# Rescheduling of the expert-weight staging and splitting across the pipeline steps, and of the bias-row transpose on the tensor engine

A Trainium2 kernel in raw Bass, reviewed for correctness before it was run.

## The reference

~~~python
import numpy as np
import jax
import jax.numpy as jnp
def _softmax(x, axis=-1):
    return jax.nn.softmax(x, axis=axis)
def _gelu(x):
    return jax.nn.gelu(x, approximate=True)
def _silu(x):
    return jax.nn.silu(x)
def _sigmoid(x):
    return jax.nn.sigmoid(x)
def _layernorm(x, axis=-1, eps=1e-05):
    m = jnp.mean(x, axis=axis, keepdims=True)
    v = jnp.var(x, axis=axis, keepdims=True)
    return (x - m) / jnp.sqrt(v + eps)
def _scatter_add(tgt, idx, src, axis=0):
    return tgt.at[idx].add(src)
def _segment_sum(src, seg, n):
    return jax.ops.segment_sum(src, seg, n)
kernel_name = 'mk_adj_ffn_d1_adj_r2_e3c1ee'
def setup_inputs(seed: int=0):
    np.random.seed(seed)
    _w = jnp.asarray
    def _rec_inputs():
        import jax
        import jax.numpy as jnp
        _gk = jax.random.key(seed)
        x = -0.0002928 + 1 * jax.random.normal(jax.random.fold_in(_gk, 1), (16, 512, 128), jnp.float32)
        _w = (1.0 + jnp.arange(512, dtype=jnp.float32)) ** (-0.5)
        _w = _w / _w.mean()
        _pij = jnp.clip(0.00390625 * _w[:, None] * _w[None, :], 0.0, 1.0)
        _a = jax.random.uniform(jax.random.fold_in(_gk, 2), (16, 512, 512)) < _pij
        _af = _a.astype(jnp.float32)
        _af = _af * jax.random.uniform(jax.random.fold_in(_gk, 3), (16, 512, 512), jnp.float32, 0.05, 0.999995)
        adj = _af
        return (x, adj)
    x, adj = _rec_inputs()
    def _L0_gnn_setup():
        import jax, jax.numpy as jnp
        import numpy as np
        B, N, D = (4, 2048, 128)
        DENSITY = 0.02
        key = jax.random.key(seed)
        kx, ka1, ka2, kwt, kbt, kwh, kth = jax.random.split(key, 7)
        x = jax.random.normal(kx, (B, N, D), dtype=jnp.float32)
        mask = jax.random.uniform(ka1, (B, N, N)) < DENSITY
        vals = jax.random.uniform(ka2, (B, N, N), dtype=jnp.float32)
        adj = jnp.where(mask, vals, 0.0).astype(jnp.float32)
        s = 0.02
        W_t = s * jax.random.normal(kwt, (D, D), dtype=jnp.float32)
        b_t = s * jax.random.normal(kbt, (D,), dtype=jnp.float32)
        W_h = s * jax.random.normal(kwh, (D, D), dtype=jnp.float32)
        theta = s * jax.random.normal(kth, (D, D), dtype=jnp.float32)
        return {'x': x, 'adj': adj, 'W_t': W_t, 'b_t': b_t, 'W_h': W_h, 'theta': theta}
    _L0_gnn_all = _L0_gnn_setup()
    _L0_gnn_in = {k: v for k, v in _L0_gnn_all.items() if k in ('W_t', 'b_t', 'W_h', 'theta')}
    del _L0_gnn_all
    def _L0_ffn_setup():
        import jax, jax.numpy as jnp
        import numpy as np
        B, S, D, F, E, K = (8, 1024, 128, 512, 8, 2)
        key = jax.random.key(seed)
        ks = jax.random.split(key, 10)
        s = 0.02
        return {'x': jax.random.normal(ks[0], (B, S, D), dtype=jnp.float32), 'Wr': jax.random.normal(ks[1], (D, E), dtype=jnp.float32) * s, 'W1s': jax.random.normal(ks[2], (D, F), dtype=jnp.float32) * s, 'b1s': jnp.zeros((F,), dtype=jnp.float32), 'W2s': jax.random.normal(ks[3], (F, D), dtype=jnp.float32) * s, 'b2s': jnp.zeros((D,), dtype=jnp.float32), 'W1p': jax.random.normal(ks[4], (E, D, F), dtype=jnp.float32) * s, 'b1p': jnp.zeros((E, F), dtype=jnp.float32), 'W2p': jax.random.normal(ks[5], (E, F, D), dtype=jnp.float32) * s, 'b2p': jnp.zeros((E, D), dtype=jnp.float32)}
    _L0_ffn_all = _L0_ffn_setup()
    _L0_ffn_in = {k: v for k, v in _L0_ffn_all.items() if k in ('Wr', 'W1s', 'b1s', 'W2s', 'b2s', 'W1p', 'b1p', 'W2p', 'b2p')}
    del _L0_ffn_all
    return {'x': x, 'adj': adj, 'L0_gnn_W_t': _L0_gnn_in['W_t'], 'L0_gnn_b_t': _L0_gnn_in['b_t'], 'L0_gnn_W_h': _L0_gnn_in['W_h'], 'L0_gnn_theta': _L0_gnn_in['theta'], 'L0_ffn_Wr': _L0_ffn_in['Wr'], 'L0_ffn_W1s': _L0_ffn_in['W1s'], 'L0_ffn_b1s': _L0_ffn_in['b1s'], 'L0_ffn_W2s': _L0_ffn_in['W2s'], 'L0_ffn_b2s': _L0_ffn_in['b2s'], 'L0_ffn_W1p': _L0_ffn_in['W1p'], 'L0_ffn_b1p': _L0_ffn_in['b1p'], 'L0_ffn_W2p': _L0_ffn_in['W2p'], 'L0_ffn_b2p': _L0_ffn_in['b2p']}
def reference(x, adj, L0_gnn_W_t, L0_gnn_b_t, L0_gnn_W_h, L0_gnn_theta, L0_ffn_Wr, L0_ffn_W1s, L0_ffn_b1s, L0_ffn_W2s, L0_ffn_b2s, L0_ffn_W1p, L0_ffn_b1p, L0_ffn_W2p, L0_ffn_b2p):
    import jax
    import jax.numpy as jnp
    def _L0_gnn_ref(x, adj, W_t, b_t, W_h, theta):
        import jax, jax.numpy as jnp
        import numpy as np
        B, N, D = (4, 2048, 128)
        DENSITY = 0.02
        in_degrees = jnp.sum(adj, axis=-1)
        norm = jnp.power(in_degrees + 1e-06, -0.5)[..., None]
        f_hom = jnp.einsum('bnd,de->bne', x, theta) * norm
        f_hom = jnp.einsum('bnm,bmd->bnd', adj, f_hom) * norm
        f_het = jnp.einsum('bnd,de->bne', x, W_h)
        gate = jax.nn.sigmoid(jnp.einsum('bnd,de->bne', x, W_t) + b_t)
        out = gate * f_hom + (1.0 - gate) * f_het
        return jax.nn.elu(out)
    def _L0_ffn_ref(x, Wr, W1s, b1s, W2s, b2s, W1p, b1p, W2p, b2p):
        import jax, jax.numpy as jnp
        import numpy as np
        B, S, D, F, E, K = (8, 1024, 128, 512, 8, 2)
        gelu = lambda t: jax.nn.gelu(t, approximate=False)
        shared = gelu(x @ W1s + b1s) @ W2s + b2s
        rw = jax.nn.softmax(x @ Wr, axis=-1)
        topw, topi = jax.lax.top_k(rw, K)
        topw = topw / jnp.sum(topw, axis=-1, keepdims=True)
        mask = jnp.sum(jax.nn.one_hot(topi, E, dtype=topw.dtype) * topw[..., None], axis=-2)
        h = gelu(jnp.einsum('bsd,edf->bsef', x, W1p) + b1p)
        priv = jnp.einsum('bsef,efd->bsed', h, W2p) + b2p
        routed = jnp.einsum('bsed,bse->bsd', priv, mask)
        return shared + routed
    x = x + _L0_gnn_ref(_layernorm(x, axis=-1), adj, L0_gnn_W_t, L0_gnn_b_t, L0_gnn_W_h, L0_gnn_theta)
    x = x + _L0_ffn_ref(_layernorm(x, axis=-1), L0_ffn_Wr, L0_ffn_W1s, L0_ffn_b1s, L0_ffn_W2s, L0_ffn_b2s, L0_ffn_W1p, L0_ffn_b1p, L0_ffn_W2p, L0_ffn_b2p)
    return x
_drawn_inputs = setup_inputs
def setup_inputs(seed=0):
    import zlib
    import numpy as np
    out = dict(_drawn_inputs(seed))
    spreads = {'L0_ffn_b1s': (0.0, 0.8),
     'L0_ffn_b2s': (0.0, 0.8),
     'L0_ffn_b1p': (0.0, 0.8),
     'L0_ffn_b2p': (0.0, 2.0)}
    factors = {'L0_gnn_b_t': 5.716,
     'L0_gnn_W_h': 8.0,
     'L0_ffn_Wr': 8.0,
     'L0_ffn_W1s': 8.0,
     'L0_ffn_W2s': 8.0,
     'L0_ffn_W1p': 8.0,
     'L0_ffn_W2p': 8.0}
    for name, (base, spread) in spreads.items():
        noise = np.random.default_rng([zlib.crc32(name.encode()), seed]).standard_normal(out[name].shape)
        drawn = base * np.exp(spread * noise) if base else spread * noise
        out[name] = jnp.asarray(drawn.astype(out[name].dtype))
    for name, factor in factors.items():
        out[name] = (out[name] * factor).astype(out[name].dtype)
    return out
~~~

## The kernel before

This version passed the check below.

Parts that the change does not touch are left out, as marked.

~~~python
from contextlib import ExitStack
import concourse.bass as bass
from concourse import mybir
ALU = mybir.AluOpType
ACT = mybir.ActivationFunctionType
AX = mybir.AxisListType
F32 = mybir.dt.float32
F16 = mybir.dt.float16
I32 = mybir.dt.int32
P = 128
WS = 64.0
BLK = 256
GROUP_BATCHES = (10, 6)
GROUPS = len(GROUP_BATCHES)
RING = 11
AHEAD = 6
EARLY = 6
ACC = 4
BIG = 1.0e30
LN_EPS, DEG_EPS = 1e-5, 1e-6
HET = 5
MIX_HOM, MIX_OUT, MIX_ELU, MIX_X2, MIX_STATS, MIX = 4, 5, 6, 7, 8, 9
R_MASK, R_GAP, R_RANK_READ, R_IDX, ROUTE = 12, 13, 16, 19, 22
def build(nc, x, adj, W_t, b_t, W_h, theta, Wr, W1s, b1s, W2s, b2s, W1p, b1p, W2p, b2p, out):
    NB, S, D = x.shape
    T = S // P
    F = W1s.shape[1]
    FC = F // P
    E = Wr.shape[1]
    assert D == P and S == 512 and F == 512 and E == 8 and NB == sum(GROUP_BATCHES) and NB % 2 == EARLY % 2 == 0
    FIRST = [sum(GROUP_BATCHES[:g]) for g in range(GROUPS + 1)]
    REG = NB * S + BLK
    NBLKS = [(2 * n * S - E) // BLK + E for n in GROUP_BATCHES]
    NBLKS = [n + n % 2 for n in NBLKS]
    BLK0 = [sum(NBLKS[:g]) for g in range(GROUPS + 1)]
    NK, MOST = sum(NBLKS), max(NBLKS)
    BG = max(GROUP_BATCHES)
    PADROW = E * REG
    MAXB = BG * S // BLK
    rows = nc.dram_tensor("expert_rows", (PADROW + BLK, 2 * D), F16, kind="Internal").ap()
    ys = [nc.dram_tensor(f"expert_out{g}", (NBLKS[g] * BLK, D), F32, kind="Internal").ap() for g in range(GROUPS)]
    xc_dram = nc.dram_tensor("xn2_t", (NB * P, 2 * S), F16, kind="Internal").ap()
    with ExitStack() as ctx:
        def sb(name, shape, dt=F32):
            return ctx.enter_context(nc.sbuf_tensor(name, shape, dt))
        def sem(name):
            return ctx.enter_context(nc.semaphore(name))
        def sem2(name):
            return [sem(name + "_even"), sem(name + "_odd")]
        ps = ctx.enter_context(nc.psum_tensor("ps", [P, 8, 512], F32))
        ident = sb("ident", [P, P])
        ident16 = sb("ident16", [P, P], F16)
        before = sb("before", [P, P], F16)
# ... lines 54 to 69 left out
        w2 = sb("w2", [P, E + 1, FC, 2, D], F16)
        b1_rows = sb("b1_rows", [P, P])
        b1 = sb("b1", [P, (E + 1) * FC])
        b2 = sb("b2", [P, E, D])
# ... lines 74 to 112 left out
        t_first = sb("t_first", [P, GROUPS + 1, E])
        t_cmp = sb("t_cmp", [P, E, MAXB])
        t_nblk = sb("t_nblk", [P, E])
        t_low = sb("t_low", [P, E, E])
        t_start = sb("t_start", [P, E])
        t_end = sb("t_end", [P, E])
        t_delta = sb("t_delta", [P, GROUPS, E])
        t_past_all = sb("t_past", [P, MOST, E])
        t_eraw_all = sb("t_eraw", [P, MOST])
        t_used_all = sb("t_used", [P, MOST])
        t_off_all = sb("t_off", [P, MOST])
        t_row_all = sb("t_row", [P, MOST])
        tab_e = sb("tab_e", [P, NK], I32)
        tab_four = sb("tab_four", [P, NK], I32)
        t_ef = sb("t_ef", [P, NK + 4])
        t_pair = sb("t_pair", [P, NK + 2])
        tab_row = sb("tab_row", [P, NK], I32)
        tab_pad = sb("tab_pad", [P, E], I32)
        y_prod_all = sb("y_prod", [P, BG * 2 * T, E])
        y_off_all = sb("y_off", [P, BG * 2 * T])
        y_idx = sb("y_idx", [P, GROUPS, BG * 2 * T], I32)
        h_sb = adj_sb
        h_hi = sb("h_hi", [P, 2, FC, 512], F16)
        h_lo = sb("h_lo", [P, 2, FC, 512], F16)
        deg_junk = h_hi[:, 0]
        rows_sb = sb("rows_sb", [P, 2, 2, 2 * D], F16)
        xb = sb("xb", [P, 2, 2, BLK], F16)
        y_sb = sb("y_sb", [P, 2, 2, D])
        y_half = sb("y_half", [P, 2, 2, D])
        xcb = sb("xcb", [P, 2, 2, S], F16)
        yg = work[:, 0:RING * 2 * T * D].rearrange("p (r j d) -> p r j d", r=RING, d=D)
        wb = sb("wb", [P, 2, 2 * T])
        acc = sb("acc", [P, ACC, T * D])
        const_in, bias_in, w_in = sem("const_in"), sem("bias_in"), sem2("w_in")
        const_made, w_high, w_low, setup_v = sem("const_made"), sem("w_high"), sem("w_low"), sem("setup_v")
        b1_turned, b1_out, pad_zeroed, empty_zeroed = sem("b1_turned"), sem("b1_out"), sem("pad_zeroed"), sem("empty_zeroed")
        x_in, adj_in, res_in = sem2("x_in"), sem2("adj_in"), sem2("res_in")
        x2_read, bt_cut = sem("x2_read"), sem("bt_cut")
        x2_saved, xc_saved, keep_saved, scattered = sem2("x2_saved"), sem2("xc_saved"), sem2("keep_saved"), sem2("scattered")
        stats1, eps1, rsq1, xn_done, deg_done = sem("stats1"), sem("eps1"), sem("rsq1"), sem("xn_done"), sem("deg_done")
        adj_turned, adj_out, xn_turned, xn_out = sem("adj_turned"), sem("adj_out"), sem("xn_turned"), sem("xn_out")
        proj_done, th_done, het_done, hom_done, mix, elu_min, elu_exp = (
            sem("proj_done"), sem("th_done"), sem("het_done"), sem("hom_done"), sem("mix"), sem("elu_min"), sem("elu_exp"))
        eps2, rsq2, xn2_done, high_done, low_done = sem("eps2"), sem("rsq2"), sem("xn2_done"), sem("high_done"), sem("low_done")
        xc_turned, xc_out, logits_done, gap_exp, rank_done, route, rows_go = (
            sem("xc_turned"), sem("xc_out"), sem("logits_done"), sem("gap_exp"), sem("rank_done"), sem("route"), sem("rows_go"))
        counted, count_done, pad_rows, tables, indices = sem("counted"), sem("count_done"), sem("pad_rows"), sem("tables"), sem("indices")
        rows_in, y_saved, rows_turned, xb_out = sem2("rows_in"), sem2("y_saved"), sem("rows_turned"), sem("xb_out")
        up_done, h_done, split_hi, split_done, down_done, y_part, y_done = (
            sem("up_done"), sem("h_done"), sem("split_hi"), sem("split_done"), sem("down_done"), sem("y_part"), sem("y_done"))
        xcb_in, out_saved, gathered = sem2("xcb_in"), [sem(f"out_saved{r}") for r in range(ACC)], [sem(f"gathered{r}") for r in range(RING)]
        sh_up, sh_h, sh_split, sh_down, sh_comb, sh_add, wb_done = (
            sem("sh_up"), sem("sh_h"), sem("sh_split"), sem("sh_down"), sem("sh_comb"), sem("sh_add"), sem("wb_done"))
        TABLES = 11
        def back(half, par, n):
            q = (par - n) % 2
            h = half + (par - n - q) // 2
            return 2 * h + q, h, q
        def known(b):
            return isinstance(b, int)
        def parts(b):
            return [not (known(b) and not 0 <= b - n < NB) for n in range(5)]
        def steps(eng, body):
            for half in (0, 1):
                body(half)
            with eng.Fori(2, NB // 2 - 1) as half:
                body(half)
            for half in range(NB // 2 - 1, NB // 2 + 2):
                body(half)
        def adds(i):
            half = GROUP_BATCHES[0] // 2
            if i < half:
                return range(2 * i, 2 * i + 2)
            return range(i + half, i + half + 1 if i < NB - EARLY - 1 else NB)
        def cut_in(step):
            first = 2 * (step - (NB - 1))
            return [n for n in (first, first + 1) if 0 <= n <= E and known(step)]
        def cut_order(n):
            return (n - 1) % (E + 1)
        block = ctx.enter_context(nc.Block())
        @block.sync
        def _(sp):
            def x_load(b, turn, p):
                if not (known(b) and b < 2):
                    sp.wait_ge(xn_done, b - 1)
                sp.dma_start(xin[:, p], x[bass.ds(b, 1)].rearrange("a (t p) d -> p (a t) d", p=P)).then_inc(x_in[p], 16)
            def adj_load(b, turn, p):
                if not (known(b) and b < 2):
                    sp.wait_ge(adj_turned, T * (b - 1))
                    sp.wait_ge(deg_done, b - 1)
                sp.dma_start(adj_sb[:, p], adj[bass.ds(b, 1)].rearrange("a (t p) m -> p (a t) m", p=P)).then_inc(adj_in[p], 16)
            def residual_load(b, turn, p):
                if not (known(b) and b < 2):
                    sp.wait_ge(xn2_done, b - 1)
                    sp.sem_inc(x2_read, 1)
                    sp.wait_ge(x2_saved[p], 16 * turn)
                sp.dma_start(x2[:, p], x[bass.ds(b, 1)].rearrange("a (t p) d -> p (a t) d", p=P)).then_inc(res_in[p], 16)
            def x2_save(b, turn, p):
                sp.wait_ge(mix, MIX * b + MIX_X2)
                sp.dma_start(x2_all[:, bass.ds(b, 1), :], x2[:, p].rearrange("p t d -> p (t d)")).then_inc(x2_saved[p], 16)
            def xc_save(b, turn, p):
                sp.wait_ge(xc_out, b + 1)
                sp.dma_start(xc_dram[bass.ds(b * P, P), :], xc[:, p].rearrange("p h s -> p (h s)")).then_inc(xc_saved[p], 16)
            def keep_save(b, turn, p):
                sp.wait_ge(route, ROUTE * (b + 1))
                sp.dma_start(keep[:, bass.ds(b, 1), :], kp[:, p]).then_inc(keep_saved[p], 16)
            def body(half):
                for par in range(2):
                    b = back(half, par, 0)[0]
                    s0, s1, s2, s3, s4 = parts(b)
                    ahead = parts(back(half, par, -1)[0])[0]
                    if ahead:
                        x_load(*back(half, par, -1))
                    if s1:
                        residual_load(*back(half, par, 1))
                    if s4:
                        keep_save(*back(half, par, 4))
                    if ahead:
                        adj_load(*back(half, par, -1))
                    if s3:
                        xc_save(*back(half, par, 3))
                    if s2:
                        x2_save(*back(half, par, 2))
                    if known(b):
                        for n in cut_in(b + 1):
                            weights_load(n)
                        if b >= NB:
                            xc_in(b - NB)
            def xc_in(b):
                sp.wait_ge(xc_saved[b % 2], 16 * (b // 2 + 1))
                if b >= 2:
                    sp.wait_ge(sh_up, FC * (b - 1))
                sp.dma_start(xcb[:, b % 2].rearrange("p h s -> p (h s)"), xc_dram[b * P:(b + 1) * P, :]).then_inc(xcb_in[b % 2], 16)
            def weights_load(n):
                e, q = cut_order(n), n % 2
                if n >= 2:
                    sp.wait_ge(w_low, n - 1)
                u, d = (W1p[e], W2p[e]) if e < E else (W1s, W2s)
                sp.dma_start(w_stage[:, q, 0, :], u).then_inc(w_in[q], 16)
                sp.dma_start(w_stage[:, q, 1, :].rearrange("p (c d) -> p c d", c=FC), d.rearrange("(c p) d -> p c d", p=P)).then_inc(w_in[q], 16)
            x_load(0, 0, 0)
            adj_load(0, 0, 0)
            for src, dst in ((W_t, w_gnn[:, 0:D]), (W_h, w_gnn[:, D:2 * D]), (theta, w_gnn[:, 2 * D:3 * D]), (Wr, wr_f[:])):
                sp.dma_start(dst, src).then_inc(const_in, 16)
            sp.dma_start(bt_row[:], b_t.rearrange("(a d) -> a d", a=1)).then_inc(const_in, 16)
            steps(sp, body)
            sp.wait_ge(pad_rows, 1)
            for e in range(E):
                row = sp.value_load(tab_pad[0:1, e:e + 1], min_val=0, max_val=PADROW - BLK)
                sp.dma_start(rows[bass.ds(row, BLK), :].rearrange("(s p) c -> p s c", p=P), zeros16[:]).then_inc(pad_zeroed, 16)
            sp.wait_ge(tables, TABLES * GROUPS + 2)
            sp.wait_ge(pad_zeroed, 16 * E)
            sp.wait_ge(empty_zeroed, 16)
            for q in range(2):
                sp.wait_ge(scattered[q], 16 * 2 * T * NB // 2)
            def block_in(k, q, first):
                row = sp.value_load(tab_row[0:1, bass.ds(k, 1)], min_val=0, max_val=PADROW)
                if not first:
                    sp.wait_ge(rows_turned, k - 1)
                sp.dma_start(rows_sb[:, q], rows[bass.ds(row, BLK), :].rearrange("(s p) c -> p s c", p=P)).then_inc(rows_in[q], 16)
            def block_out(g, n, q):
                sp.wait_ge(y_done, BLK0[g] + n + 1)
                sp.dma_start(ys[g][bass.ds(n * BLK, BLK), :].rearrange("(s p) d -> p s d", p=P), y_sb[:, q]).then_inc(y_saved[q], 16)
            for k in range(AHEAD):
                block_in(k, k % 2, k < 2)
                if k == 1:
                    for b in range(4, EARLY + 2):
                        xc_in(b)
            for g in range(GROUPS):
                tail = AHEAD if g == GROUPS - 1 else 0
                with sp.Fori(0, (NBLKS[g] - tail) // 2) as half:
                    for q in range(2):
                        block_in(BLK0[g] + 2 * half + q + AHEAD, q, False)
                        block_out(g, 2 * half + q, q)
                for n in range(NBLKS[g] - tail, NBLKS[g]):
                    block_out(g, n, n % 2)
            def out_to(b):
                sp.wait_ge(sh_add, 2 * T * (b + 1))
                sp.dma_start(out[b].rearrange("(t p) d -> p t d", p=P), acc[:, b % ACC].rearrange("p (t d) -> p t d", d=D)
                             ).then_inc(out_saved[b % ACC], 16)
            for i in range(NB - EARLY):
                if EARLY + i + 2 < NB:
                    xc_in(EARLY + i + 2)
                if i > 0:
                    for b in adds(i - 1):
                        out_to(b)
            for b in adds(NB - EARLY - 1):
                out_to(b)
            for r in range(ACC):
                sp.wait_ge(out_saved[r], 16 * len(range(r, NB, ACC)))
        @block.gpsimd
        def _(pool):
            pool.memset(zeros16[:], 0.0).then_inc(const_made, 1)
            pool.memset(b1_rows[:], 0.0).then_inc(const_made, 1)
            pool.wait_ge(const_made, 2)
            pool.dma_start(b1_rows[0:E * FC, :], b1p.rearrange("e (c p) -> (e c) p", p=P)).then_inc(bias_in, 16)
            pool.dma_start(b1_rows[E * FC:(E + 1) * FC, :], b1s.rearrange("(c p) -> c p", p=P)).then_inc(bias_in, 16)
            pool.dma_start(b2[:], b2p.rearrange("(a e) d -> a e d", a=1).to_broadcast([P, E, D])).then_inc(bias_in, 16)
            pool.dma_start(b2s_bc[:], b2s.rearrange("(a d) -> a d", a=1).to_broadcast([P, D])).then_inc(bias_in, 16)
            pool.dma_start(rows[PADROW:PADROW + BLK, :].rearrange("(s p) c -> p s c", p=P), zeros16[:]).then_inc(empty_zeroed, 16)
            pool.memset(ident[:], 0.0).then_inc(const_made, 1)
            pool.memset(before[:], 1.0).then_inc(const_made, 1)
            pool.memset(ones16[:], 1.0).then_inc(const_made, 1)
            pool.memset(mhalf[:], -0.5).then_inc(const_made, 1)
            pool.memset(eps[:, :, 0:1], LN_EPS).then_inc(const_made, 1)
            pool.memset(eps[:, :, 1:2], DEG_EPS).then_inc(const_made, 1)
            pool.iota(iota_e[:], [[0, T], [1, E]], base=0, channel_multiplier=0, allow_small_or_imprecise_dtypes=True).then_inc(const_made, 1)
            pool.wait_ge(const_made, 9)
            pool.affine_select(out=ident[:], in_=ident[:], compare_op=ALU.not_equal, fill=1.0, base=0,
                               pattern=[[-1, P]], channel_multiplier=1).then_inc(const_made, 1)
            pool.affine_select(out=before[:], in_=before[:], compare_op=ALU.is_gt, fill=0.0, base=0,
                               pattern=[[1, P]], channel_multiplier=-1).then_inc(const_made, 1)
            pool.wait_ge(const_made, 11)
            pool.tensor_copy(ident16[:], ident[:]).then_inc(const_made, 1)
            pool.iota(blk_iota[:], [[1, MOST]], base=0, channel_multiplier=0, allow_small_or_imprecise_dtypes=True).then_inc(const_made, 1)
            pool.iota(cap_iota[:], [[BLK, MAXB]], base=0, channel_multiplier=0, allow_small_or_imprecise_dtypes=True).then_inc(const_made, 1)
            pool.iota(reg_base[:], [[REG, E]], base=0, channel_multiplier=0, allow_small_or_imprecise_dtypes=True).then_inc(const_made, 1)
            pool.memset(prefix[:], 0.0).then_inc(const_made, 1)
            pool.memset(lower[:], 0.0).then_inc(const_made, 1)
            pool.wait_ge(const_made, 17)
# ... lines 333 to 381 left out
        def _(act):
# ... lines 383 to 434 left out
            def xc_to_sbuf(half, par):
# ... lines 436 to 439 left out
                act.activation(xc[:, p].rearrange("p h s -> p (h s)"), ps[:, 6].bitcast(F16), ACT.Copy).then_inc(xc_out, 1)
            def shared_gelu(b, q, first):
                for c in range(FC):
                    act.wait_ge(sh_up, FC * b + c + 1)
                    if c == 0 and not first:
                        act.wait_ge(sh_split, b - 1)
                        act.wait_ge(sh_down, b - 1)
# ... lines 447 to 454 left out
            def body(half):
                for par in range(2):
# ... lines 457 to 482 left out
                    if s1:
                        messages(half, par, (0, 1, 2, 3))
                    for n in cut_in(b):
                        cut_high(n)
                    if known(b) and b == 0:
                        act.wait_ge(b1_turned, 1)
                        act.activation(b1[:], ps[:, 6, 0:(E + 1) * FC], ACT.Copy).then_inc(b1_out, 1)
                    if known(b) and b == NB + 3:
# ... lines 491 to 495 left out
            act.wait_ge(sh_split, EARLY)
            def gelu(k, q, first):
                e = act.value_load(tab_e[0:1, bass.ds(k, 1)], min_val=0, max_val=E - 1)
                if not first:
                    act.wait_ge(split_done, k - 1)
                for c in range(FC):
# ... lines 502 to 505 left out
                    if c % 2:
                        last.then_inc(h_done, 1)
            def xb_to_sbuf(k, q, first):
                act.wait_ge(rows_turned, k + 1)
                if not first:
                    act.wait_ge(up_done, 2 * (k - 1))
                act.activation(xb[:, q].rearrange("p h s -> p (h s)"), ps[:, 6 + q].bitcast(F16)[:, 0:2 * BLK], ACT.Copy).then_inc(xb_out, 1)
# ... lines 513 to 528 left out
        def _(dve):
# ... lines 530 to 741 left out
            def body(half):
                for par in range(2):
# ... lines 744 to 755 left out
                    choose(half, par, s1, s2, s3)
                    for n in cut_in(b):
                        cut_low(n)
                    if known(b) and b == NB + 3:
# ... lines 760 to 762 left out
            def cut_router_weights():
                dve.wait_ge(const_in, 16 * 5)
                dve.wait_ge(bias_in, 16 * 4)
                dve.tensor_scalar(wr16[:, 0], wr_f[:], WS, None, ALU.mult).then_inc(setup_v, 1)
                dve.tensor_tensor(b2[:], b2[:], b2s_bc[:].unsqueeze(1).to_broadcast([P, E, D]), ALU.add).then_inc(setup_v, 1)
# ... lines 768 to 821 left out
            def add_up(b):
# ... lines 823 to 830 left out
                for k in range(2):
                    if k == 1:
                        dve.wait_ge(sh_add, 2 * T * b + T)
                    for t in range(T):
                        a = total[:, t * D:(t + 1) * D]
                        dve.scalar_tensor_tensor(out=a, in0=yg[:, r, k * T + t], scalar=wb[:, q, k * T + t:k * T + t + 1],
                                                 in1=a if k else x2_all[:, b, t * D:(t + 1) * D],
                                                 op0=ALU.mult, op1=ALU.add).then_inc(sh_add, 1)
            for q in range(2):
# ... lines 840 to 871 left out
            dve.wait_ge(sh_down, EARLY)
            def split(k, q, first):
                dve.wait_ge(h_done, 2 * (k + 1))
                if not first:
                    dve.wait_ge(down_done, k - 1)
                dve.tensor_copy(h_hi[:, q, :, 0:BLK], h_sb[:, q, :, 0:BLK]).then_inc(split_hi, 1)
                dve.wait_ge(split_hi, k + 1)
                dve.tensor_tensor(h_lo[:, q, :, 0:BLK], h_sb[:, q, :, 0:BLK], h_hi[:, q, :, 0:BLK], ALU.subtract).then_inc(split_done, 1)
            def y_to_sbuf(k, turn, q, first):
                e = dve.value_load(tab_e[0:1, bass.ds(k, 1)], min_val=0, max_val=E - 1)
                dve.wait_ge(down_done, k + 1)
                if not first:
                    dve.wait_ge(y_saved[q], 16 * turn)
                o = ps[:, 4 + q].rearrange("p (s h d) -> p s h d", s=2, h=2)
# ... lines 886 to 911 left out
        def _(pe):
            def turn_adj(half, par, n, j):
# ... lines 914 to 918 left out
                for t in range(T):
                    last = pe.transpose(ps[:, j % 2, t * P:(t + 1) * P], adj_sb[:, p, t, j * P:(j + 1) * P], ident[:])
                last.then_inc(adj_turned, 1)
            def turn_xn(half, par):
# ... lines 923 to 926 left out
                for t in range(T):
                    last = pe.transpose(ps[:, 2, t * P:(t + 1) * P], xn[:, t], ident[:])
                last.then_inc(xn_turned, 1)
            def turn_xc(half, par):
                b, turn, p = back(half, par, 3)
                pe.wait_ge(low_done, b + 1)
                if known(b) and b == 0:
                    pe.wait_ge(b1_out, 1)
                else:
                    pe.wait_ge(xc_out, b)
                for h in range(2):
                    for t in range(T):
                        last = pe.transpose(ps[:, 6].bitcast(F16)[:, h * S + t * P:h * S + (t + 1) * P], xr[:, p, t, h], ident16[:])
                last.then_inc(xc_turned, 1)
            def project(half, par, tiles):
                b, turn, p = back(half, par, 1)
                pe.wait_ge(xn_out, b + 1)
                for t in tiles:
                    if not (known(b) and b == 0 and t < 2):
                        tb, tt = (b, t - 2) if t >= 2 else (b - 1, t + 2)
                        pe.wait_ge(het_done, HET * tb + tt + 1)
                    lhs = xn_t[:, t * P:(t + 1) * P]
                    pe.matmul(ps[:, 3 + t % 2, 0:3 * D], lhs, w_gnn[:], start=True, stop=False)
                    pe.matmul(ps[:, 3 + t % 2, 0:D], ones16[0:1, :], bt16[:, 0], start=False, stop=False)
                    pe.matmul(ps[:, 3 + t % 2, 0:D], ones16[0:1, :], bt16[:, 1], start=False, stop=True).then_inc(proj_done, 1)
            def logits(half, par):
                b, turn, p = back(half, par, 3)
                pe.wait_ge(xc_out, b + 1)
                if known(b) and b == 0:
                    pe.wait_ge(setup_v, 3)
                else:
                    pe.wait_ge(route, ROUTE * (b - 1) + R_RANK_READ)
                for t in range(T):
                    o = ps[:, 7, t * E:(t + 1) * E]
                    hi, lo = (xc[:, p, h, t * P:(t + 1) * P] for h in range(2))
                    pe.matmul(o, hi, wr16[:, 0], start=True, stop=False)
                    pe.matmul(o, hi, wr16[:, 1], start=False, stop=False)
                    last = pe.matmul(o, lo, wr16[:, 0], start=False, stop=True)
                last.then_inc(logits_done, 1)
            def homophily(half, par):
                b, turn, p = back(half, par, 2)
                pe.wait_ge(adj_out, T * (b + 1))
                pe.wait_ge(th_done, T * (b + 1))
                if not (known(b) and b == 0):
                    pe.wait_ge(mix, MIX * (b - 1) + MIX_HOM)
                for t in range(T):
                    for j in range(T):
                        last = pe.matmul(ps[:, 5, t * D:(t + 1) * D], adj_t[:, j, t * P:(t + 1) * P], f_sb[:, j],
                                         start=(j == 0), stop=(j == T - 1))
                last.then_inc(hom_done, 1)
            def rank(half, par):
                b, turn, p = back(half, par, 3)
                pe.wait_ge(route, ROUTE * b + R_MASK)
                def o(t):
                    return ps[:, 7, 64 + t * E:64 + T * E]
                pe.matmul(o(0), before[:], r_mask[:, p].rearrange("p t e -> p (t e)"), start=True, stop=False)
                for t in range(T - 1):
                    for u in range(t + 1, T):
                        pe.matmul(ps[:, 7, 64 + u * E:64 + (u + 1) * E], ones16[:], r_mask[:, p, t], start=False, stop=False)
                for u in range(T):
                    last = pe.matmul(ps[:, 7, 64 + u * E:64 + (u + 1) * E], ones16[:], prefix[:, p], start=False, stop=(u == T - 1))
                last.then_inc(rank_done, 1)
            def body(half):
                for par in range(2):
                    b = back(half, par, 0)[0]
                    s0, s1, s2, s3, s4 = parts(b)
                    if s2:
                        homophily(half, par)
                    if s1:
                        turn_xn(half, par)
                    if s3:
                        turn_xc(half, par)
                    if s1:
                        turn_adj(half, par, 1, 2)
                        turn_adj(half, par, 1, 3)
                    if s3:
                        logits(half, par)
                    if s1:
                        project(half, par, (0, 1))
                    if s0:
                        turn_adj(half, par, 0, 0)
                    if s1:
                        project(half, par, (2, 3))
                    if s0:
                        turn_adj(half, par, 0, 1)
                    if s3:
                        rank(half, par)
                    if known(b) and b == NB + 1:
                        pe.wait_ge(w_low, 1)
                        shared_up(0, 0, 0, True)
                    if known(b) and b == NB + 2:
                        shared_up(1, 1, 0, False)
            def shared_up(b, q, turn, first):
                pe.wait_ge(xcb_in[q], 16 * (turn + 1))
                for c in range(FC):
                    if not first:
                        pe.wait_ge(sh_h, FC * (b - 1) + c + 1)
                    hi, lo = (w1[:, E, h, c * P:(c + 1) * P] for h in range(2))
                    pe.matmul(ps[:, c], hi, xcb[:, q, 0], start=True, stop=False)
                    pe.matmul(ps[:, c], hi, xcb[:, q, 1], start=False, stop=False)
                    pe.matmul(ps[:, c], lo, xcb[:, q, 0], start=False, stop=True).then_inc(sh_up, 1)
            def shared_down(b, q, first):
                pe.wait_ge(sh_split, b + 1)
                if not first:
                    pe.wait_ge(sh_comb, b - 1)
                for t in range(T):
                    o = ps[:, 4 + q, t * D:(t + 1) * D]
                    for c in range(FC):
                        hh, hl = h_hi[:, q, c, t * P:(t + 1) * P], h_lo[:, q, c, t * P:(t + 1) * P]
                        pe.matmul(o, hh, w2[:, E, c, 0], start=(c == 0), stop=False)
                        pe.matmul(o, hh, w2[:, E, c, 1], start=False, stop=False)
                        last = pe.matmul(o, hl, w2[:, E, c, 0], start=False, stop=(c == FC - 1))
                last.then_inc(sh_down, 1)
            pe.wait_ge(const_made, 12)
            pe.wait_ge(const_in, 16 * 5)
            pe.wait_ge(bt_cut, 2)
            pe.wait_ge(bias_in, 16 * 4)
            pe.transpose(ps[:, 6, 0:P], b1_rows[:], ident[:]).then_inc(b1_turned, 1)
            steps(pe, body)
            pe.wait_ge(counted, 3)
            last = pe.matmul(ps[:, 7, 128:128 + GROUPS * E], ones16[:], t_own[:].rearrange("p g e -> p (g e)"), start=True, stop=True)
            last.then_inc(count_done, 1)
            for b in range(EARLY):
                shared_down(b, b % 2, b < 2)
                if b + 2 < EARLY:
                    shared_up(b + 2, b % 2, b // 2 + 1, False)
            pe.wait_ge(tables, TABLES * GROUPS + 2)
            pe.wait_ge(w_low, E + 1)
            pe.wait_ge(sh_h, FC * EARLY)
            pe.wait_ge(sh_comb, EARLY)
            def expert(k):
                return pe.value_load(tab_e[0:1, bass.ds(k, 1)], min_val=0, max_val=E - 1)
            def turn_rows(k, turn, q, first):
                pe.wait_ge(rows_in[q], 16 * (turn + 1))
                if not first:
                    pe.wait_ge(xb_out, k - 1)
                for h in range(2):
                    for t in range(BLK // P):
                        last = pe.transpose(ps[:, 6 + q].bitcast(F16)[:, h * BLK + t * P:h * BLK + (t + 1) * P],
                                            rows_sb[:, q, t, h * D:(h + 1) * D], ident16[:])
                last.then_inc(rows_turned, 1)
            def up(e, k, q, first):
                pe.wait_ge(xb_out, k + 1)
                if not first:
                    pe.wait_ge(h_done, 2 * (k - 1))
                for c in range(FC):
                    o = ps[:, 2 * q + c // 2, (c % 2) * BLK:(c % 2 + 1) * BLK]
                    hi, lo = (w1[:, bass.ds(e, 1), h, c * P:(c + 1) * P].rearrange("p a f -> p (a f)") for h in range(2))
                    pe.matmul(o, hi, xb[:, q, 0], start=True, stop=False)
                    pe.matmul(o, hi, xb[:, q, 1], start=False, stop=False)
                    last = pe.matmul(o, lo, xb[:, q, 0], start=False, stop=True)
                    if c % 2:
                        last.then_inc(up_done, 1)
            def down(e, k, q, first):
                pe.wait_ge(split_done, k + 1)
                if not first:
                    pe.wait_ge(y_done, k - 1)
                o = ps[:, 4 + q].rearrange("p (s h d) -> p s h d", s=2, h=2)
                for c in range(FC):
                    w = w2[:, bass.ds(e, 1), c].rearrange("p a h d -> p (a h d)")
                    for s in range(BLK // P):
                        pe.matmul(ps[:, 4 + q, 2 * s * D:2 * (s + 1) * D], h_hi[:, q, c, s * P:(s + 1) * P], w,
                                  start=(c == 0 and s == 0), stop=False)
                    for s in range(BLK // P):
                        last = pe.matmul(o[:, s, 0], h_lo[:, q, c, s * P:(s + 1) * P], w[:, 0:D],
                                         start=False, stop=(c == FC - 1 and s == BLK // P - 1))
                last.then_inc(down_done, 1)
            turn_rows(0, 0, 0, True)
            turn_rows(1, 0, 1, True)
            for k in range(2):
                up(expert(k), k, k, True)
                turn_rows(k + 2, 1, k, False)
            for k in range(2):
                up(expert(k + 2), k + 2, k, False)
                turn_rows(k + 4, 2, k, False)
                down(expert(k), k, k, True)
            with pe.Fori(1, NK // 2 - 2) as half:
                four = pe.value_load(tab_four[0:1, bass.ds(2 * half, 1)], min_val=0, max_val=E ** 4 - 1)
                for q in range(2):
                    k = 2 * half + q
                    up(four // E ** (q + 2) % E, k + 2, q, False)
                    turn_rows(k + 4, half + 2, q, False)
                    down(four // E ** q % E, k, q, False)
            for k in range(NK - 4, NK):
                if k + 2 < NK:
                    up(expert(k + 2), k + 2, k % 2, False)
                down(expert(k), k, k % 2, False)
            pe.wait_ge(h_done, 2 * NK)
            pe.wait_ge(y_done, NK)
            shared_up(EARLY, 0, EARLY // 2, True)
            with pe.Fori(EARLY // 2, NB // 2 - 1) as half:
                shared_up(2 * half + 1, 1, half, False)
# ... lines 1119 to 1124 left out
_INS = ['x', 'adj', 'L0_gnn_W_t', 'L0_gnn_b_t', 'L0_gnn_W_h', 'L0_gnn_theta', 'L0_ffn_Wr', 'L0_ffn_W1s', 'L0_ffn_b1s',
        'L0_ffn_W2s', 'L0_ffn_b2s', 'L0_ffn_W1p', 'L0_ffn_b1p', 'L0_ffn_W2p', 'L0_ffn_b2p']
_OUTS = [((16, 512, 128), 'float32')]
def kernel(**inputs):
# ... lines 1129 to 1134 left out
    for name in _INS:
        a = _np.ascontiguousarray(inputs[name])
        arrays[f"in_{name}_dram"] = a
        args.append(nc.dram_tensor(f"in_{name}_dram", a.shape, _mybir.dt.from_np(a.dtype), kind="ExternalInput").ap())
    for i, (shape, dtype) in enumerate(_OUTS):
        dt = _mybir.dt.from_np(_np.dtype(dtype))
        args.append(nc.dram_tensor(f"out_{i}_dram", shape, dt, kind="ExternalOutput").ap())
    build(nc, *args)
    r = _run(nc, [arrays], core_ids=[0])
    got = tuple(r.results[0][f"out_{i}_dram"] for i in range(len(_OUTS)))
    return got[0]
~~~

## The change

The nine weight sets (the shared one and eight experts) are loaded into a two-slot stage and split into fp16 high and low parts by the scalar and vector engines. Previously all nine were handled in the last five pipeline steps. The new `CUTS` table handles five of them in steps 0 to 2, while the pipeline is still filling, and the other four in steps 15 to 17, so the drain of the first phase is shorter. The transpose of `b1_rows` moves from before the steps to the end of step 0, so the tensor engine does not wait for the bias DMAs before its first adjacency transposes.

~~~diff
--- before.py
+++ after.py
@@ -183,11 +183,11 @@
             half = GROUP_BATCHES[0] // 2
             if i < half:
                 return range(2 * i, 2 * i + 2)
             return range(i + half, i + half + 1 if i < NB - EARLY - 1 else NB)
+        CUTS = {0: (0, 1), 1: (2, 3), 2: (4,), NB - 1: (5,), NB: (6,), NB + 1: (7, 8)}
         def cut_in(step):
-            first = 2 * (step - (NB - 1))
-            return [n for n in (first, first + 1) if 0 <= n <= E and known(step)]
+            return CUTS.get(step, ()) if known(step) else ()
         def cut_order(n):
             return (n - 1) % (E + 1)
         block = ctx.enter_context(nc.Block())
         @block.sync
@@ -254,8 +254,10 @@
             adj_load(0, 0, 0)
             for src, dst in ((W_t, w_gnn[:, 0:D]), (W_h, w_gnn[:, D:2 * D]), (theta, w_gnn[:, 2 * D:3 * D]), (Wr, wr_f[:])):
                 sp.dma_start(dst, src).then_inc(const_in, 16)
             sp.dma_start(bt_row[:], b_t.rearrange("(a d) -> a d", a=1)).then_inc(const_in, 16)
+            for n in cut_in(0):
+                weights_load(n)
             steps(sp, body)
             sp.wait_ge(pad_rows, 1)
             for e in range(E):
                 row = sp.value_load(tab_pad[0:1, e:e + 1], min_val=0, max_val=PADROW - BLK)
@@ -1010,8 +1012,11 @@
                     if s0:
                         turn_adj(half, par, 0, 1)
                     if s3:
                         rank(half, par)
+                    if known(b) and b == 0:
+                        pe.wait_ge(bias_in, 16 * 4)
+                        pe.transpose(ps[:, 6, 0:P], b1_rows[:], ident[:]).then_inc(b1_turned, 1)
                     if known(b) and b == NB + 1:
                         pe.wait_ge(w_low, 1)
                         shared_up(0, 0, 0, True)
                     if known(b) and b == NB + 2:
@@ -1039,10 +1044,8 @@
                 last.then_inc(sh_down, 1)
             pe.wait_ge(const_made, 12)
             pe.wait_ge(const_in, 16 * 5)
             pe.wait_ge(bt_cut, 2)
-            pe.wait_ge(bias_in, 16 * 4)
-            pe.transpose(ps[:, 6, 0:P], b1_rows[:], ident[:]).then_inc(b1_turned, 1)
             steps(pe, body)
             pe.wait_ge(counted, 3)
             last = pe.matmul(ps[:, 7, 128:128 + GROUPS * E], ones16[:], t_own[:].rearrange("p g e -> p (g e)"), start=True, stop=True)
             last.then_inc(count_done, 1)
~~~

## The check

The check is the build for the chip, then a run in the instruction-level simulator with its race detector on. The run must end, and the outputs must be finite and agree with the reference within bounds. The ways it can end:

A. it passes
B. a data race: two accesses to the same memory (SBUF, PSUM or DRAM) that nothing orders, a PSUM bank conflict among them
C. a semaphore race: a wait that different increments can meet, or an increment or clear that is not ordered with a wait and can change what the wait sees
D. deadlock or hang: instructions wait on each other for ever, whether the build finds the cycle, the simulator stops, or the run times out
E. NaN or inf turns up in an output or on the way
F. wrong values: finite, but they differ from the reference by more than the check allows
G. a read of memory that was never written or still holds another tile's data, or an access out of bounds
H. the build refuses the kernel: no space, an operand or instruction that the hardware rules do not allow, or a check of the builder such as low-precision accumulation
I. the chip stops the program with an error

## The review, before the run

**Coverage of the table.** `CUTS` lists 0,1 / 2,3 / 4 / 5 / 6 / 7,8, so each n in 0..8 appears once and in order. The keys are 0, 1, 2, 15, 16 and 17. `steps` unrolls halves 0, 1 and 7..9, so b is a Python int for 0..3 and 14..19, and every key is reached. The sync engine issues `cut_in(b + 1)` at the end of body b, and the new loop before `steps(sp, body)` covers step 0. Inside the Fori, `known(step)` is false and nothing is emitted.

**Stage slots.** `weights_load(n)` uses slot n % 2 and waits `w_low >= n - 1`, so cut n-2 has finished with that slot. `w_in[0]` receives n = 0, 2, 4, 6, 8 and `w_in[1]` receives 1, 3, 5, 7, at 32 each, in the same order as before. Two loads of one slot are never in flight together.

**Deadlock at the start.**
- Loads 0 and 1 have no wait.
- In body 0 the sync engine issues `x_load(1)` and `adj_load(1)`, then blocks on `w_low >= 1` and `>= 2`. DVE meets these at the end of step 0, after ACT's `cut_high(0)` and `cut_high(1)`.
- In body 1 load 4 needs `w_low >= 3`, met in DVE step 1. The loads for that step were issued earlier.
- This is the shape that already worked at steps 15 and 16, with more stages active.
- ACT's wait on `b1_turned` comes after its cuts. PE reaches the transpose after two `turn_adj` calls that use banks 0 and 1 for the first time. No cycle appears.

**Bank 6.** PE writes it at the end of step 0, ACT reads it behind `b1_turned`, and `turn_xc(0)` at step 3 waits `b1_out`. No visible code touches bank 6 in between. `b1_rows` is covered by `const_made >= 12` and the moved `bias_in` wait.

**Lost transitive ordering at the end (least trust).** `shared_up(0)` at PE step 17 overwrites banks 0..3. Its own wait `w_low >= 1` says nothing about batch 15's readers. The order comes through `xcb_in[0]`: in body 16 the sync engine waits inside `weights_load` before `xc_in(0)`.
- Before, that body loaded 4 and 5, and `w_low >= 4` meant DVE step 16.
- Now it loads 7 and 8, and `w_low >= 7` means `cut_low(6)`, which `NB: (6,)` also places in DVE step 16, behind ACT step 16's `cut_high(6)`.

The chain therefore still covers batch 15's step-16 readers of these banks. It also covers the degree pass, which uses `adj_sb` and `deg_junk`, before `h_sb` and `h_hi` are reused.

Bodies 17 and 18 no longer wait on `w_low`.
- `shared_up(1)` then depends on `xcb_in[1]` and on `sh_h` per bank, which suffices for banks 0..3.
- Bank 5's last mix (batch 15) precedes `turn_xc(15)` through `low_done`. That call is earlier in PE order than any `shared_down`.
- `xcb` is its own tensor, and `xc_in(2)` still waits `sh_up`.
- The remaining DVE and ACT steps look like ordinary loop steps, which never had a cut.

**Early writes to the weights.** `w2` is its own tensor and is now filled from step 0. `w1` and `w_stage` are defined in lines not shown. At step 15 all pipeline stages ran beside them, and at step 16 all but the first, so they likely do not share bytes with a stage buffer. The residual risk is a share with a setup-only buffer such as `bt_row` or `wr_f`.

**Consumers.** PE still waits `w_low >= 1` before the shared weights and `w_low >= E + 1` before the experts. The total of `w_low` is still nine.

**Numerics and build.** The arithmetic and `cut_order` are unchanged. No new tensors, semaphores or operand shapes appear.

Chances: A 0.89, B 0.04, C 0.01, D 0.03, E 0.003, F 0.01, G 0.01, H 0.005, I 0.002.

Forecast: A.

## The result

The version passed the check.

## An earlier try

An earlier version of this change deadlocked:

~~~text
DeadlockException: Deadlock detected!
simulate(): machine quiescent with 49 timeline(s) still parked — deadlock:
  core 0 I-1546: parked on SemWait { wait: SyncWait { sync_type: semaphore, id: 102, ant_name: Some("w_in_even"), wait_mode: sem_ge_imm, wait_value: Some(32), wait_reg: None }, receive_overhead_ns: 8 }
  core 0 I-1547: parked on DeviceAcquire { device: Engine { engine: Activation, component: WAIT_STAGE }, role: OTHER, parts: DeviceParts { mask: 65535, mode: 0 } }
  core 0 I-1549: parked on DeviceAcquire { device: Engine { engine: Activation, component: WAIT_STAGE }, role: OTHER, parts: DeviceParts { mask: 65535, mode: 0 } }
  core 0 I-1550: parked on DeviceAcquire { device: Engine { engine: Activation, component: WAIT_STAGE }, role: OTHER, parts: DeviceParts { mask: 65535, mode: 0 } }
  core 0 I-1552: parked on DeviceAcquire { device: Engine { engine: Activation, component: WAIT_STAGE }, role: OTHER, parts: DeviceParts { mask: 65535, mode: 0 } }
  core 0 I-1554: parked on DeviceAcquire { device: Engine { engine: Activation, component: WAIT_STAGE }, role: OTHER, parts: DeviceParts { mask: 65535, mode: 0 } }
[cut]
~~~

From that version to this one:

~~~diff
--- before.py
+++ after.py
@@ -249,18 +249,20 @@
                     sp.wait_ge(w_low, n - 1)
                 u, d = (W1p[e], W2p[e]) if e < E else (W1s, W2s)
                 sp.dma_start(w_stage[:, q, 0, :], u).then_inc(w_in[q], 16)
                 sp.dma_start(w_stage[:, q, 1, :].rearrange("p (c d) -> p c d", c=FC), d.rearrange("(c p) d -> p c d", p=P)).then_inc(w_in[q], 16)
             x_load(0, 0, 0)
             adj_load(0, 0, 0)
             for src, dst in ((W_t, w_gnn[:, 0:D]), (W_h, w_gnn[:, D:2 * D]), (theta, w_gnn[:, 2 * D:3 * D]), (Wr, wr_f[:])):
                 sp.dma_start(dst, src).then_inc(const_in, 16)
             sp.dma_start(bt_row[:], b_t.rearrange("(a d) -> a d", a=1)).then_inc(const_in, 16)
+            for n in cut_in(0):
+                weights_load(n)
             steps(sp, body)
             sp.wait_ge(pad_rows, 1)
             for e in range(E):
                 row = sp.value_load(tab_pad[0:1, e:e + 1], min_val=0, max_val=PADROW - BLK)
                 sp.dma_start(rows[bass.ds(row, BLK), :].rearrange("(s p) c -> p s c", p=P), zeros16[:]).then_inc(pad_zeroed, 16)
             sp.wait_ge(tables, TABLES * GROUPS + 2)
             sp.wait_ge(pad_zeroed, 16 * E)
             sp.wait_ge(empty_zeroed, 16)
             for q in range(2):
~~~

## Which parts matter

Each of these was run through the same check:

- the change without its part at lines 187 to 189 (from `def cut_in(step):`) of the kernel before: passed the check
- the change without its part at lines 1014 to 1014 (from `if known(b) and b == NB + 1:`) of the kernel before: deadlocked ("DeadlockException: Deadlock detected! / simulate(): machine quiescent with 49 timeline(s) still parked — deadlock: /   core 0 I-1556: parked on SemWait { wait: SyncWait { sync_type: semaphore, id: 108, ant_name: Some("b1_turned"), wait_mode: sem_ge_imm, wait_value: Some(1), wait_reg: None }, receive_overhead_ns: 8 }")
- the change without its part at lines 1043 to 1044 (from `pe.wait_ge(bias_in, 16 * 4)`) of the kernel before: failed with a data race ("PsumBankConflict: PSUM bank conflict (core 0): Activation READ(ps) and the earlier PE WRITE(ps) both use PSUM bank 6, partitions 0-31, and nothing orders them: the earlier instruction is PE instruction #10 and engine Activation is only synchronized with PE instructions through #1. Two engines may not access one 2048-byte PSUM bank within the same 32-partition quadrant at the same time, reads included and whether or not their bytes overlap (here partitions 0-127 on PE and 0-127 on Activation): the bank is one single-ported RAM per partition and the hardwa")

## Why

**Why the start holds.** `cut_in(0)` now yields weight sets 0 and 1. The only call in the sync engine's steps is `for n in cut_in(b + 1)`, so the steps can load nothing for step 0. The new loop before `steps(sp, body)` issues loads 0 and 1. For both, `if n >= 2` is false, so they wait for nothing.

The earlier try lacked this loop and deadlocked. ACT was parked on `w_in_even` at 32, the count that the first load of slot 0 gives with its two DMAs of 16 each. In code order the sync engine came to the end of body 0 without load 0. There `cut_in(1)` gives 2 and 3, and load 2 waits `w_low >= 1`. That count needs set 0 to be cut first, so load 2 cannot supply the missing 32. The dump is cut before it shows the sync engine's own line.

**Later loads.** Load n waits `w_low >= n - 1`.
- Loads 2 and 3, issued in body 0, need the cuts of step 0.
- Load 4, issued in body 1, needs cut 2 of step 1.
- Loads 5 and 6, issued in bodies 14 and 15, need counts 4 and 5, reached by step 2.
- Loads 7 and 8, issued in body 16, need counts 6 and 7, from steps 15 and 16.

Each wait looks back to a step whose own loads of `x` and `adj`, where it has any, stand earlier in the sync engine's order, and the passing run met no cycle.

**The bias transpose and bank 6.** It must appear exactly once, and two runs show both sides.
- Without the new call the transpose is nowhere, and ACT deadlocks on `b1_turned` at 1.
- With the old call kept there are two. Counting PE instructions, the old transpose is #1, the two `turn_adj` calls of step 0 are #2 to #9, and the second transpose is #10. ACT's wait for `b1_turned >= 1` is met by #1, so its read of bank 6 is unordered with #10. The tool names exactly #10 and "through #1".

In the passing version the single increment orders ACT's read after the write. `pe.wait_ge(b1_out, 1)` in `turn_xc` for batch 0 orders the next write of bank 6.

The run that kept the old `cut_in` passed. There `cut_in(0)` starts from -30 and yields nothing, so the new loop is empty. The transpose move therefore stands without the table.

**The end of the steps.** `shared_up(0)` has no bank wait for its first use of banks 0 to 3, only `xcb_in[0]` and `w_low >= 1`. The latter is now met from step 0.
- Earlier in PE's step 17, `homophily` for batch 15 waits `adj_out >= 64` and `th_done >= 64`.
- In body 16 the sync engine passes `w_low >= 7` in load 8 before it issues `xc_in(0)`. Count 7 is the cut of set 6, placed in step 16 by `NB: (6,)`. The old schedule waited for count 4 at that place, also a step-16 cut.

A table that put every cut in the first steps would drop that link. Whether something would then race is not run.

**Not settled.** The run that kept the old `cut_in` still waited for a step-16 cut at that place, and no run used a table without such a wait. Whether the `w_low >= 7` link is needed, or other waits cover those banks, is therefore open. The bodies of `cut_high` and `cut_low` and the definitions of `w_stage` and `w1` are left out. That the early writes overlap nothing still in use rests on the passing run.

## On a chip

The pass does not show that the new schedule is faster: the Trainium skill's page "DMA: Bandwidth & Descriptors" says DMAs from all issuing engines share the same 16 DMA engines, so the early weight loads share those engines with the first `x` and `adj` loads. No timing is shown, and no chip run is shown.

## The review in hindsight

The forecast was right. The deciding steps were "Loads 0 and 1 have no wait", with the new loop before `steps(sp, body)` named as their source, and the walk of the `w_low` counts of loads 2 to 4 back to the cuts of steps 0 and 1. The earlier try confirms that loop as the piece on which the start depends. The bank 6 paragraph named the right pair, `b1_turned` before ACT's read and `b1_out` before `turn_xc`, and the two runs with a transpose missing or doubled bear out the first of the two; no run tests `b1_out`.

The place given the least trust, the `xcb_in[0]` chain through `w_low >= 7`, was counted correctly, but no run tests it. The review leaned on that chain and did not mention that `homophily` for batch 15, earlier in PE's step 17, already waits `adj_out >= 64` and `th_done >= 64`, which closes part of the question directly.

## What to carry to other kernels

When a schedule table is shifted earlier and a producer issues work one step ahead, check that any work the table lists for step 0 has its own prologue issue; without it the first consumer waits for a load that no code issues. When an instruction that raises a semaphore is moved, count it once and only once: none hangs the waiter, and two let the wait pass on the first while the second can write under the reader. When waits move with the table, look also for later accesses that were ordered through those waits by the same engine's program order.
